# A change to a kernel

A Trainium2 kernel in raw Bass. Each change is traced through the code before it is run; then its result is given, and at the end why.

## The inputs

From the reference program:

~~~python
kernel_name = 'mk_vit_tower_d1_tok_img1024_r4_97afcf'
~~~

The reference program's inputs, by name, type and shape:

~~~text
x: float32 [16, 256, 256, 1]
L0_tok_Wa: float32 [1024, 1]
L0_tok_ba: float32 [1]
L0_tok_Wd1: float32 [3072, 3]
L0_tok_bd1: float32 [3]
L0_tok_Wd2: float32 [12288, 3]
L0_tok_bd2: float32 [3]
L0_tok_Wd3: float32 [49152, 3]
L0_tok_bd3: float32 [3]
L0_attn_W1: float32 [256, 768]
L0_attn_b1: float32 [768]
L0_attn_Wp: float32 [256, 256]
L0_attn_bp: float32 [256]
L0_ffn_Wp1: float32 [256, 128]
L0_ffn_bp1: float32 [128]
L0_ffn_Wp2: float32 [128, 8]
L0_ffn_bp2: float32 [8]
L0_ffn_W1: float32 [8, 256, 512]
L0_ffn_b1: float32 [8, 512]
L0_ffn_W2: float32 [8, 512, 256]
L0_ffn_b2: float32 [8, 256]
L0_ffn_Wo: float32 [256, 256]
L0_ffn_bo: float32 [256]
~~~

## The kernel

This version passes the check below. Parts that the changes do not touch are left out, as marked.

~~~python
from contextlib import ExitStack
import numpy as np
import concourse.bass as bass
from concourse import mybir
F32 = mybir.dt.float32
F32R = mybir.dt.float32r
BF16 = mybir.dt.bfloat16
U32 = mybir.dt.uint32
ALU = mybir.AluOpType
ACT = mybir.ActivationFunctionType
AX = mybir.AxisListType.X
P = 128
B, S, E = 16, 256, 256
H, D = 16, 16
NX, FF, NAV = 8, 512, 128
TT, CH, FT = S // P, E // P, FF // P
EPS = 1e-5
BLK = S // 8
IPT = P // BLK
TILES = B // IPT
UPI = 2
HU = H // UPI
UNITS = B * UPI
GH = 4
SLOTS = 6
KQ = SLOTS * D
KM = KQ + 2
RING = 4
BIG = -1.0e6
# ... lines 30 to 37 stand in the diff
    bounce = nc.dram_tensor("bounce", [RING, 2, 3, P, S], BF16).ap()
    with ExitStack() as ctx:
        def sb(name, shape, dt=F32):
            return ctx.enter_context(nc.sbuf_tensor(name, shape, dt))
        def sem(name):
            return ctx.enter_context(nc.semaphore(name))
        S1 = ctx.enter_context(nc.psum_tensor("S1", [P, 1536], F32))
        S2 = ctx.enter_context(nc.psum_tensor("S2", [P, 1536], F32))
        PO = ctx.enter_context(nc.psum_tensor("PO", [P, 512], F32))
        PM = ctx.enter_context(nc.psum_tensor("PM", [P, 512], F32))
        hN = sb("hN", [P, B * TT, E])
# ... lines 49 to 55 stand in the diff
        ve = sb("ve", [P, 2, TT])
        rstd = sb("rstd", [P, 2, TT])
        xn = sb("xn", [P, 2, TT, E])
        xTH = sb("xTH", [P, 2, CH, S], F32R)
        xTL = sb("xTL", [P, 2, CH, S], F32R)
        idx8 = sb("idx8", [B // 2, 2, 8], U32)
# ... lines 62 to 64 left out
        def sb(name, shape, dt=F32):
            return early.enter_context(nc.sbuf_tensor(name, shape, dt))
        QP = sb("QP", [P, RING, HU, S], BF16)
        KP = sb("KP", [P, RING, HU, S], BF16)
        arena = sb("arena", [P, ARENA])
        cur = [0]
        def carve(n):
            a = arena[:, cur[0]:cur[0] + n]
            cur[0] += n
            return a
        w1H = sb("w1H", [P, CH, 3, E], F32R)
        w1L = sb("w1L", [P, CH, 3, E], F32R)
        w1_sb = QP[:, :, :, :].rearrange("p r h t -> p (r h t)")[:, 0:2 * CH * 3 * E].bitcast(F32).rearrange(
            "p (c o e) -> p c o e", c=CH, o=3)
# ... lines 79 to 82 left out
        QF = sb("QF", [P, 2, 2, S])
        QR = sb("QR", [P, 2, 2, S])
        QB = sb("QB", [P, 2, 2, 3, S], BF16)
        Va = sb("Va", [P, 2, TT, H, D, 2])
        PT = sb("PT", [P, 2, 1536])
        OS = sb("OS", [P, 2, 2, S])
        AU = sb("AU", [P, 2, S])
        SC = sb("SC", [P, 2, S])
        AC = sb("AC", [P, RING, S])
# ... lines 92 to 119 stand in the diff
        wH = late("wH", CH * FF + FT * E)
        wL = late("wL", CH * FF + FT * E)
# ... lines 122 to 128 left out
        cur[0] = 0
        def carve(n):
            a = farena[:, cur[0]:cur[0] + n]
            cur[0] += n
            return a
# ... lines 134 to 155 left out
        gact = carve(B)
        logit = carve(NX)
# ... lines 158 to 182 stand in the diff
        s_rstd = sem("s_rstd")
        s_xn = sem("s_xn")
# ... lines 185 to 188 left out
        s_w1 = sem("s_w1")
        s_d = sem("s_d")
        s_qa = sem("s_qa")
# ... lines 192 to 254 left out
        def need(eng, s, v):
            if not isinstance(v, int) or v > 0:
                eng.wait_ge(s, v)
        def h_row(n, tt):
            return hN[:, bass.ds(n * TT + tt, 1), :].rearrange("p o e -> p (o e)")
        def bcast(ap, shape):
            return ap.to_broadcast(shape)
        FIRST, LAST = -3 * UPI, UNITS + 1
        LOOP0, LOOPS = 4, 5
# ... lines 264 to 270 stand in the diff
                    body(it * 4 + (LOOP0 + k), it * 2 + (LOOP0 + k) // 2, k, it + LOOP0 // RING)
            for u in range(ROUTE0, UNITS - 1):
# ... lines 273 to 276 left out
        def images(eng, body, count, done=0):
# ... lines 278 to 280 left out
            with eng.Fori(max(done // 2, 1), turns) as it:
                for b in range(2):
                    body(it * 2 + b, b, it)
            for n in range(turns * 2, count):
# ... lines 285 to 328 stand in the diff
            return not isinstance(n, int) or 0 <= n < B
        def y_ps(b):
# ... lines 331 to 356 stand in the diff
                    select(u, 0)
                if unit_ok(w):
                    need(pool, s_hi, w + 1)
                    need(pool, s_lo, w - 1)
                    pool.tensor_tensor(QR[:, odd, :, :], QF[:, odd, :, :], QB[:, odd, :, 0, :],
                                       ALU.subtract).then_inc(s_r1, 1)
                if unit_ok(u):
                    select(u, 1)
                if unit_ok(w):
                    need(pool, s_mid, w + 1)
                    pool.tensor_tensor(QB[:, odd, :, 2, :], QR[:, odd, :, :], QB[:, odd, :, 1, :],
                                       ALU.subtract).then_inc(s_lo, 1)
                if not odd and image_ok(n + 3):
                    b = (k // 2 + 3) % 2
                    need(pool, s_stat, (n + 4) * TT)
                    pool.sem_inc(s_turn, 1)
                    pool.tensor_scalar(ve[:, b, :], mv[:, b, :, 1], EPS, None, ALU.add).then_inc(s_dev, 1)
                    need(pool, s_dev, n + 4)
                    pool.tensor_tensor(rstd[:, b, :], ve[:, b, :], half[:, :], ALU.pow).then_inc(s_rstd, 1)
                if odd and image_ok(n + 3):
                    need(pool, s_xn, (n + 4) * TT)
                    for tt in range(TT):
                        a = h_row(n + 3, tt)
                        pool.tensor_tensor(a, a, bp_sb[:, :], ALU.add).then_inc(s_bp, 1)
            def select(u, g):
                need(pool, s_exp, u * 2 + (g + 1))
                pool.sem_inc(s_turn, 1)
                pt = PT[:, g, :]
                for v in (pt[:, 0:1024].rearrange("p (h q) -> p h q", h=GH)[:, :, 0:P],
# ... lines 386 to 432 stand in the diff
                    pool.tensor_tensor(lrstd[0:NR, :], lve[0:NR, :], half[0:NR, 0:1], ALU.pow).then_inc(f_lrs, 1)
            def split_1(n, b):
                need(pool, f_h1, n + 1)
                pool.tensor_tensor(wL[b][:, W1_], WX[b][:, W1_], wH[b][:, W1_], ALU.subtract).then_inc(f_l1, 1)
# ... lines 437 to 473 left out
        def _(sp):
            def need_sp(s, v):
# ... lines 476 to 498 stand in the diff
                    b = (k - 1) % 2
                    need_sp(s_os, u)
                    need_sp(s_ac, u - 2)
                    for c, dst in ((0, AU), (1, SC)):
                        sp.dma_start(dst[:, b, :], OS[c:P:2, b, :, :]).then_inc(s_oc[b], 16)
                if unit_ok(w):
                    r = (k + 3) % RING
                    need_sp(s_scr, (w + 1) * 16)
                    need_sp(s_p2, (w - 3) * 2)
                    for o, dst, plan in ((0, QP, ((0, 0, 3, 3), (3, 0, 2, 2), (5, 0, 1, 1))),
                                         (1, KP, ((0, 0, 1, 3), (3, 1, 1, 2), (5, 2, 1, 1)))):
                        for at, part0, parts, count in plan:
                            src = bounce[r, o, part0:part0 + parts].rearrange("s (d h) t -> (s d) (h t)", h=HU)
                            if parts < count:
# ... lines 513 to 531 stand in the diff
                        sp.dma_start(wp2_sb, wp2).then_inc(f_w, 16)
                        sp.dma_start(bp1_sb, bp1).then_inc(f_w, 16)
                        sp.dma_start(bp2_sb[0:NR, :], bcast(bp2, [NR, NX])).then_inc(f_w, 16)
                    sp.wait_ge(s_h2, (part_ + 1) * NR)
                    i0 = part_ * NR * TT
                    sp.dma_start(lastr[0:NR, :], hN[P - 1:P, i0 + 1:i0 + NR * TT:TT, :]).then_inc(f_last, 16)
# ... lines 538 to 578 left out
            for b in range(2):
                sp.wait_ge(f_out[b], 16 * (B // 2))
        @block.scalar
        def _(act):
# ... lines 583 to 607 stand in the diff
                    exponential(u, 0)
                if unit_ok(w):
                    need(act, s_d, w + 1)
                    need(act, s_lo, w - 1)
                    for o in range(2):
                        nc.scalar.activation(QF[:, odd, o, :], PM[:, o * S:(o + 1) * S], ACT.Identity,
# ... lines 614 to 633 left out
                if odd and image_ok(n + 3):
# ... lines 635 to 637 left out
                    nc.scalar.copy(xTH[:, (k // 2 + 3) % 2, :, :].rearrange("p c t -> p (c t)"),
                                   PM[:, :]).then_inc(s_xh, 1)
            def exponential(u, g):
# ... lines 641 to 649 stand in the diff
                    nc.scalar.activation(gact[:, 0:NR], PM[:, 0:NR], ACT.Gelu, bias=bp1_sb).then_inc(f_gae, 1)
            slots(act, slot, router)
            def ffn_xh(n, b):
                need(act, f_tr, n + 1)
                need(act, f_u, (n - 1) * 2)
                nc.scalar.copy(xH[b], PM[:, :]).then_inc(f_xh, 1)
# ... lines 656 to 716 left out
            ffn(3, 1, 1)
            images(act, ffn, B - 1, done=4)
# ... lines 719 to 828 stand in the diff
                dve.drain()
                for tt in range(TT):
                    dve.bn_aggr(mv[:, b, tt, :], stat[:, b, tt, :]).then_inc(done, 1)
# ... lines 832 to 837 left out
            def slot(u, n, k, lap):
# ... lines 839 to 844 left out
                if unit_ok(u + 1):
# ... lines 846 to 850 left out
                    dve.scalar_tensor_tensor(out=mB[:, b, 1, :], in0=S1[0:TT * HU, 1024:1024 + P], scalar=-1.0,
                                             in1=mB[:, b, 0, :], op0=ALU.mult, op1=ALU.subtract).then_inc(s_ms, 1)
                if unit_ok(v):
                    row_max(v, k + 2, 0)
                if unit_ok(w):
                    need(dve, s_qa, (w + 1) * 2)
# ... lines 857 to 863 stand in the diff
                if unit_ok(v):
                    row_max(v, k + 2, 1)
# ... lines 866 to 895 left out
            def row_max(v, kv, g):
# ... lines 897 to 900 left out
                dve.tensor_reduce(m[:, :, 1],
# ... lines 902 to 908 stand in the diff
                    dve.wait_ge(f_last, 16 * (part_ + 1))
                    if part_ == 0:
# ... lines 911 to 1012 left out
        def _(pe):
            mm = pe.matmul
            def three(out_, w_parts, x_parts, pick_w, pick_x, start, stop):
                (wh, wl), (xh, xl) = w_parts, x_parts
                mm(out_, pick_w(wh), pick_x(xh), start=start, stop=False)
# ... lines 1018 to 1029 stand in the diff
                    need(pe, s_qp[r], (lap + kv // RING + 1) * 96)
                need(pe, s_mx, v * 4 + 2 * g)
                for hh in range(0, GH, 2):
                    dst = S1[:, hh * S:(hh + 2) * S].rearrange("p (h q) -> p h q", h=2)[:, :, P:S]
                    mm(dst, identb[:, :], maskb[:, :].rearrange("p (o k) -> p o k", o=1).to_broadcast([P, 2, P]),
# ... lines 1035 to 1062 left out
            def weighted(u, n, k, g):
# ... lines 1064 to 1068 left out
                for kt in range(TT):
                    for j in range(GH):
# ... lines 1071 to 1073 left out
                        else:
                            dst = PO[32 * j:32 * j + 32, g * S + P:(g + 1) * S]
                            pr = PT[:, g, 1024 + j * P:1024 + (j + 1) * P]
                        ins = mm(dst, vb[:, kt, h, :, :].rearrange("p d c -> p (d c)"), pr,
                                 start=(kt == 0), stop=(kt == 1), skip_group_check=True)
                ins.then_inc(s_pv, 1)
            def pm_free(u, n, odd, step, sem_, count):
                if not isinstance(u, int):
                    return need(pe, sem_, count)
                if u >= UNITS - 1:
                    need(pe, f_xt, 1 if u < UNITS else 2)
# ... lines 1085 to 1091 stand in the diff
                need(pe, s_xt, min(n + 3, B))
            def slot(u, n, k, lap):
# ... lines 1094 to 1143 left out
                if odd and image_ok(n + 3):
                    pm_free(u, n, odd, 3, s_h2, n)
                    need(pe, s_xn, (n + 4) * TT)
                    for c in range(CH):
                        for tt in range(TT):
# ... lines 1149 to 1155 stand in the diff
                    settle(part_, step)
                    for c in range(CH):
                        ins = pe.transpose(PM[:, c * NR:(c + 1) * NR], lastr[0:NR, c * P:(c + 1) * P], ident[0:NR, 0:NR])
                    ins.then_inc(f_lt, 1)
                if step == 3:
                    settle(part_, step)
                    pe.wait_ge(f_lte, part_ + 1)
                    for c in range(CH):
                        ins = mm(PM[:, 0:NR], wp1_sb[:, c * NAV:(c + 1) * NAV], lastT[:, c * NR:(c + 1) * NR],
# ... lines 1165 to 1253 left out
    wd = np.concatenate(fine + [a["L0_tok_Wa"].reshape(BLK, -1)], axis=1)
    bd = np.concatenate([a["L0_tok_bd3"], a["L0_tok_bd2"], a["L0_tok_bd1"], a["L0_tok_ba"]]).reshape(1, 10)
# ... lines 1256 to 1266 left out
    rows = lambda m: m.reshape(-1, P, m.shape[1]).transpose(1, 0, 2).reshape(P, -1)
# ... lines 1268 to 1285 left out
~~~

## The check

Each version is built for the chip and then run in the instruction-level simulator with its race detector on. The run must end, and the outputs must be finite and agree with the reference within bounds. A version can fail by a data race, a semaphore race, a deadlock, NaN or inf, wrong values, a read of memory that it has not written, or a refusal by the build. The simulator fills memory that was never written with NaN and refuses most reads of bytes that still belong to an earlier tile. The race detector takes semaphore waits and drains, with what follows from them, as order. Queue order serves between TensorE's matmuls and transposes, except in the row-tile case below; on another engine it does not order a compute instruction's write after an earlier compute instruction's read, whatever the distance. It also counts as data races, when nothing orders them, two engines on one PSUM bank and 32-partition quadrant, reads included; two matmuls from different row tiles of one tiling mode into one bank and quadrant; and two Pool instructions in which different Q7 cores both read or both write the same 16 partitions, the cores being counted from each operand's start partition. A wait on an engine's compute instruction covers its earlier compute instructions. Most reads of SBUF or PSUM bytes last written under another tensor's name are refused, padding included.

## Change 1, to the kernel above

~~~diff
--- before.py
+++ after.py
@@ -30,8 +30,12 @@
 LVL = ((4, 128), (2, 64), (1, 32))
 LW = [3 * r * c for r, c in LVL]
 WD_OFF = [0, 3 * LW[0], 3 * (LW[0] + LW[1]), 3 * sum(LW)]
-CONSTANTS = 12 + IPT
+CONSTANTS = 21
 WD_W = 3 * sum(LW) + LVL[2][0] * LVL[2][1]
+WD_AT = [0, 3 * LW[0], 3 * (LW[0] + LW[1]), 3 * sum(LW)]
+XC_W = 2 * (128 + 64 + 32)
+NJ, CB = 10, 8
+SYNTH = (2, 2, 2, 3, 3, 4)
 ARENA = 16960
 WX_W = CH * FF + FT * E + FT + CH
 def tower(nc, x, wd, bd, w1, bqk, bv, wp, bp, wp1, bp1, wp2, bp2, wx, wo, bo, out):
@@ -49,7 +53,6 @@
         ident = sb("ident", [P, P])
         identb = sb("identb", [P, P], BF16)
         maskb = sb("maskb", [P, P], BF16)
-        blkones = sb("blkones", [P, P])
         half = sb("half", [P, 2])
         stat = sb("stat", [P, 2, TT, 6])
         mv = sb("mv", [P, 2, TT, 2])
@@ -92,28 +95,31 @@
         mx = sb("mx", [P, 2, TT * HU])
         cur[0] = 0
         flat4 = lambda m: m[:, :, :, :].rearrange("p a b c -> p (a b c)")
-        X = carve(8 * E)
-        ALO = [flat4(QF)] + [carve(2 * r * c) for r, c in LVL[1:]]
-        AHI = [flat4(QR)] + [carve(2 * r * c) for r, c in LVL[1:]]
-        SLO = [AC[:, :, :].rearrange("p a b -> p (a b)")] + [carve(2 * r * c) for r, c in LVL[1:]]
-        SHI = [flat4(OS)] + [carve(2 * r * c) for r, c in LVL[1:]]
-        DT = [carve(n) for n in LW]
-        GT = [carve(n) for n in LW]
-        AA = [carve(r * c) for r, c in LVL]
-        GA = [carve(r * c) for r, c in LVL]
-        RX = carve(8 * E)
-        WD = carve(WD_W)
-        part = carve(10)
-        z = carve(10)
-        ez = carve(10)
-        es = carve(10)
-        zmax = carve(3)
-        zsum = carve(4)
-        zrec = carve(4)
-        wg = carve(10)
-        bdt = carve(10)
-        wscale = carve(10)
+        DETAIL = [carve(9 * w).rearrange("p (j b c) -> p j b c", j=3, b=3) for r, w in LVL]
+        COARSE = carve(32)
+        COMBO = [carve(9 * w).rearrange("p (k j c) -> p k j c", k=3, j=3) for r, w in LVL]
+        ROWS = [carve(2 * TT * P).rearrange("p (h t m) -> p h t m", h=2, t=TT) for _ in LVL]
+        assert cur[0] <= B * XC_W
+        cur[0] = 0
+        XC = carve(B * XC_W).rearrange("p (n k) -> p n k", k=XC_W)
+        WPX = carve(TT * E * NJ)
+        DK = carve(4 * 8 * 3).rearrange("p (m b s) -> p m b s", m=4, b=8)
+        CF = carve(B * 4 * 3).rearrange("p (n m s) -> p n m s", n=B, m=4)
+        G8 = carve(B * 4 * 8).rearrange("p (n m b) -> p n m b", n=B, m=4)
+        GX = [carve(4 * P) for _ in range(2)]
+        MJ = carve(P // 8)
         assert cur[0] <= ARENA
+        Y1S = [OS[:, b, 0, :] for b in range(2)]
+        PROD = PT[:, 0, :].rearrange("p (n m b s) -> p n m b s", n=B, m=4, b=8)
+        qf, qr = flat4(QF), flat4(QR)
+        ONES, DIAG, RED, QS = qf[:, 0:128], qf[:, 128:256], qf[:, 256:272], qf[:, 272:432]
+        MC, PAIR, QUAD = qf[:, 432:440], qf[:, 440:444], qf[:, 444:446]
+        z, ez, wg = (qr[:, i * 160:(i + 1) * 160].rearrange("p (n j) -> p n j", n=B) for i in range(3))
+        zmax = qr[:, 480:528].rearrange("p (n l) -> p n l", n=B)
+        zsum = qr[:, 528:592].rearrange("p (n l) -> p n l", n=B)
+        zrec = qr[:, 592:656].rearrange("p (n l) -> p n l", n=B)
+        coarse = qr[:, 656:704].rearrange("p (n l) -> p n l", n=B)
+        bdt = qr[:, 704:714]
         early.close()
         def late(name, n, dt=F32R):
             return [ctx.enter_context(nc.sbuf_tensor(f"{name}{b}", [P, n], dt))[:, :] for b in range(2)]
@@ -158,25 +164,25 @@
         top8 = carve(NX)
         assert cur[0] <= FARENA
         s_cst = sem("s_cst")
+        s_zero = sem("s_zero")
+        s_rows = sem("s_rows")
+        s_combo = sem("s_combo")
         s_ones = sem("s_ones")
-        s_x = sem("s_x")
-        s_wdc = sem("s_wdc")
-        s_wd = sem("s_wd")
+        s_x = [[sem(f"s_x{tt}{g}") for g in range(4)] for tt in range(TT)]
+        s_wq = [sem(f"s_wq{l}") for l in range(3)]
+        s_bd = sem("s_bd")
         s_wts = sem("s_wts")
-        s_xfree = sem("s_xfree")
-        s_dhi = sem("s_dhi")
-        s_prod = sem("s_prod")
-        s_psum = sem("s_psum")
-        s_slo = sem("s_slo")
-        s_shi = sem("s_shi")
-        s_part = sem("s_part")
+        s_wpx = sem("s_wpx")
+        s_wpa = sem("s_wpa")
+        s_wpv = sem("s_wpv")
+        s_logit = sem("s_logit")
+        s_diag = sem("s_diag")
         s_zps = sem("s_zps")
         s_z = sem("s_z")
         s_ez = sem("s_ez")
-        s_wg = sem("s_wg")
-        s_gate = sem("s_gate")
-        s_recd = sem("s_recd")
-        s_recp = sem("s_recp")
+        s_gx = sem("s_gx")
+        s_y = sem("s_y")
+        s_y1 = sem("s_y1")
         s_h0 = sem("s_h0")
         s_stat = sem("s_stat")
         s_dev = sem("s_dev")
@@ -264,7 +270,7 @@
         ROUTE0 = LOOP0 + 4 * LOOPS
         NR = B // 2
         def slots(eng, body, router):
-            for u in range(FIRST + 3, LOOP0):
+            for u in range(0, LOOP0):
                 body(u, u // 2, u, 0)
             with eng.Fori(0, LOOPS) as it:
                 for k in range(4):
@@ -285,44 +291,36 @@
                 body(n, n % 2, n // 2)
         def nothing(t):
             pass
-        def tiles(eng, gates, synthesis, slot, split=nothing):
-            def first(i):
-                slot(FIRST + i, (FIRST + i) // 2, FIRST + i, 0)
-            gates(0)
-            synthesis(0)
-            with eng.Fori(1, TILES - 1) as t:
-                gates(t)
-                synthesis(t)
+        def prologue(eng, synth, slot):
             eng.wait_ge(s_wts, 16 * 5)
             eng.wait_ge(s_ones, 3)
-            first(0)
-            first(1)
-            split(TILES)
-            gates(TILES - 1)
-            first(2)
-            synthesis(TILES - 1)
-        def first_tile(t):
-            return isinstance(t, int) and t == 0
-        def last_tile(t):
-            return isinstance(t, int) and t == TILES - 1
-        fr, fc = LVL[0]
-        VROWS = 5
-        x3 = X.rearrange("p (r c) -> p r c", r=2 * fr)
-        rx3 = RX.rearrange("p (r c) -> p r c", r=2 * fr)
-        alo3, ahi3, slo3, shi3 = (m.rearrange("p (r c) -> p r c", r=2 * fr) for m in (ALO[0], AHI[0], SLO[0], SHI[0]))
-        d4, g4 = (m.rearrange("p (k r c) -> p k r c", k=3, r=fr) for m in (DT[0], GT[0]))
-        def rows_out(eng, need_eng, t):
-            need_eng(s_recd, t + 1)
-            need_eng(s_recp, t + 1)
-            for i in range(IPT):
-                for tt in range(TT):
-                    p0 = BLK * i + BLK // TT * tt
-                    eng.dma_start(h_row(t * IPT + i, tt),
-                                  RX[p0:p0 + BLK // TT, :].rearrange("p (r e) -> p r e", r=8)).then_inc(s_h0, 16)
-        def columns_merged(eng, r0, r1):
-            lo, hi = slo3[:, r0:r1, :], shi3[:, r0:r1, :]
-            eng.tensor_tensor(rx3[:, r0:r1, 0::2], lo, hi, ALU.add)
-            return eng.tensor_tensor(rx3[:, r0:r1, 1::2], lo, hi, ALU.subtract)
+            n = 0
+            for i, count in enumerate(SYNTH):
+                for m in range(n, n + count):
+                    synth(m)
+                n += count
+                slot(FIRST + i, (FIRST + i) // 2, FIRST + i, 0)
+        hN4 = hN[:, :, :].rearrange("p (n t) e -> p n t e", t=TT)
+        wpx = WPX.rearrange("p (t b j c) -> p t b j c", t=TT, b=E // CB, j=NJ)
+        LEVELS = ((2, 0), (2, 1), (1, 0), (1, 1), (0, 0), (0, 1))
+        def wpx_bank(i):
+            return (S1, S2)[i % 6 // 3][:, i % 3 * 512:(i % 3 + 1) * 512]
+        def wpx_copy(i):
+            tt, (l, var) = i // 6, LEVELS[i % 6]
+            bank = wpx_bank(i)
+            js, w = (3, 3, 4)[l], LVL[l][1]
+            dst = wpx[:, tt, :, 3 * l:3 * l + js, :].rearrange("p b j c -> p j b c")
+            src = bank[:, 0:js * w]
+            if l == 0:
+                return [(dst[:, :, :, var::2], src.rearrange("p (j b c) -> p j b c", j=js, c=4))]
+            if l == 1:
+                src = src.rearrange("p (j b h) -> p j b h", j=js, h=2)
+                return [(dst[:, :, :, 4 * h + 2 * var:4 * h + 2 * var + 2],
+                         src[:, :, :, h:h + 1].to_broadcast([P, js, 32, 2])) for h in range(2)]
+            return [(dst[:, :, :, 4 * var:4 * var + 4],
+                     src.rearrange("p (j b o) -> p j b o", j=js, o=1).to_broadcast([P, js, 32, 4]))]
+        def y_bank(n):
+            return (S2[:, 0:512], S2[:, 512:1024])[n % 2], (S2[:, 1024:1280], PO[:, 0:E])[n % 2]
         def unit_ok(u):
             return not isinstance(u, int) or 0 <= u < UNITS
         def image_ok(n):
@@ -331,26 +329,37 @@
             return (S1 if b == 0 else S2)[:, 1024:1536]
         def g_ps(b, cols):
             return (S1 if b == 0 else S2)[:, cols]
+        def detail(l, rr):
+            r, w = LVL[l]
+            return wd[:, WD_AT[l]:WD_AT[l] + 9 * r * w].rearrange("k (b r c) -> k r b c", b=9, r=r)[:, rr, :, :]
         block = ctx.enter_context(nc.Block())
         @block.gpsimd
         def _(pool):
             pool.memset(ident[:, :], 0.0).then_inc(s_cst, 1)
             pool.memset(identb[:, :], 0.0).then_inc(s_cst, 1)
             pool.memset(maskb[:, :], 0.0).then_inc(s_cst, 1)
-            pool.memset(blkones[:, :], 0.0).then_inc(s_cst, 1)
             pool.memset(half[:, :], -0.5).then_inc(s_cst, 1)
-            for l in range(3):
-                pool.memset(wscale[:, 3 * l:3 * l + 3], 0.25 ** (l + 1)).then_inc(s_cst, 1)
-            pool.memset(wscale[:, 9:10], 0.25 ** 3).then_inc(s_cst, 1)
-            pool.wait_ge(s_cst, 9)
+            pool.wait_ge(s_zero, 3)
+            for l in (2, 1, 0):
+                r, w = LVL[l]
+                for tt in range(TT):
+                    lo = ROWS[l][:, 0, tt, :].rearrange("p (i r e) -> p i r e", i=16, r=r)
+                    for rr in range(r):
+                        v = lo[:, :, rr, :]
+                        pool.affine_select(out=v, in_=v, compare_op=ALU.not_equal, fill=1.0, base=-(BLK * rr + 16 * tt),
+                                           pattern=[[-1, 16], [0, 8 // r]], channel_multiplier=1).then_inc(s_cst, 1)
+            pool.wait_ge(s_cst, 18)
             for m in (ident, identb):
                 pool.affine_select(out=m[:, :], in_=m[:, :], compare_op=ALU.not_equal, fill=1.0, base=0,
                                    pattern=[[-1, P]], channel_multiplier=1).then_inc(s_cst, 1)
             pool.affine_select(out=maskb[:, :], in_=maskb[:, :], compare_op=ALU.is_ge, fill=BIG, base=0,
                                pattern=[[-1, P]], channel_multiplier=1).then_inc(s_cst, 1)
-            for i in range(IPT):
-                pool.wait_ge(s_cst, 12 + i)
-                pool.memset(blkones[BLK * i:BLK * i + BLK, BLK * i:BLK * i + BLK], 1.0).then_inc(s_cst, 1)
+            pool.wait_ge(s_cst, CONSTANTS)
+            pool.memset(KP[KQ:P, 0:2, :, :], 1.0).then_inc(s_ones, 1)
+            pool.wait_ge(s_ones, 1)
+            pool.memset(KP[KQ:P, 2:RING, :, :], 1.0).then_inc(s_ones, 1)
+            pool.wait_ge(s_ones, 2)
+            pool.memset(Va[:, :, :, :, :, 1], 1.0).then_inc(s_ones, 1)
             def slot(u, n, k, lap):
                 w, odd = u + 4, k % 2
                 if unit_ok(u):
@@ -386,47 +395,9 @@
                           pt[:, 1024:1536].rearrange("p (h q) -> p h q", h=GH)):
                     pool.affine_select(out=v, in_=v, compare_op=ALU.is_ge, fill=0.0, base=0,
                                        pattern=[[0, GH], [1, P]], channel_multiplier=-1).then_inc(s_sel, 1)
-            def high_columns(t):
-                need(pool, s_x, (t + 1) * 16)
-                pool.tensor_tensor(ahi3, x3[:, :, 0::2], x3[:, :, 1::2], ALU.subtract).then_inc(s_xfree, 1)
-            def high_details(t):
-                if not first_tile(t):
-                    need(pool, s_gate, t * 10)
-                need(pool, s_xfree, (t + 1) * 2)
-                pool.tensor_tensor(d4[:, 1], ahi3[:, 0::2, :], ahi3[:, 1::2, :], ALU.add).then_inc(s_dhi, 1)
-                pool.tensor_tensor(d4[:, 2], ahi3[:, 0::2, :], ahi3[:, 1::2, :], ALU.subtract).then_inc(s_dhi, 1)
-            def tile_gates(t):
-                need(pool, s_part, t * 4 + 1)
-                need(pool, s_dhi, (t + 1) * 2)
-                w0 = WD_OFF[0] + 2 * LW[0]
-                pool.tensor_tensor(PT[:, 1, 0:LW[0]], DT[0], WD[:, w0:w0 + LW[0]], ALU.mult).then_inc(s_prod, 1)
-            def tile_synthesis(t):
-                if not last_tile(t):
-                    high_columns(t + 1)
-                need(pool, s_gate, t * 10 + 9)
-                pool.tensor_tensor(shi3[:, 0::2, :], g4[:, 1], g4[:, 2], ALU.add).then_inc(s_shi, 1)
-                pool.tensor_tensor(shi3[:, 1::2, :], g4[:, 1], g4[:, 2], ALU.subtract).then_inc(s_shi, 1)
-                need(pool, s_slo, t + 1)
-                need(pool, s_shi, (t + 1) * 2)
-                if not first_tile(t):
-                    need(pool, s_h0, t * (16 * IPT * TT))
-                columns_merged(pool, VROWS, 2 * fr).then_inc(s_recp, 1)
-                if not last_tile(t):
-                    high_details(t + 1)
-            pool.wait_ge(s_cst, CONSTANTS)
-            pool.memset(KP[KQ:P, 0:2, :, :], 1.0).then_inc(s_ones, 1)
-            pool.wait_ge(s_ones, 1)
-            high_columns(0)
-            high_details(0)
-            pool.wait_ge(s_dhi, 2)
-            pool.memset(KP[KQ:P, 2:RING, :, :], 1.0).then_inc(s_ones, 1)
-            pool.wait_ge(s_ones, 2)
-            pool.memset(Va[:, :, :, :, :, 1], 1.0).then_inc(s_ones, 1)
-            pool.wait_ge(s_wd, 16 * (IPT + 1))
-            def split_w1(t):
-                pool.wait_ge(s_w1, 1)
-                pool.tensor_tensor(w1L[:, :, :, :], w1_sb, w1H[:, :, :, :], ALU.subtract).then_inc(s_w1, 1)
-            tiles(pool, tile_gates, tile_synthesis, slot, split_w1)
+            pool.wait_ge(s_w1, 1)
+            pool.tensor_tensor(w1L[:, :, :, :], w1_sb, w1H[:, :, :, :], ALU.subtract).then_inc(s_w1, 1)
+            prologue(pool, nothing, slot)
             def router(part_, step):
                 if step == 1:
                     need(pool, f_lst, part_ + 1)
@@ -476,23 +447,18 @@
                 need(sp, s, v)
                 if not isinstance(v, int):
                     sp.sem_inc(sp_turn, 1)
-            sp.dma_start(X, x[0]).then_inc(s_x, 16)
-            for part_, c0, c1 in ((s_wdc, WD_OFF[1], WD_W), (s_wd, 0, WD_OFF[1])):
-                for i in range(IPT):
-                    sp.dma_start(WD[BLK * i:BLK * i + BLK, c0:c1], wd[:, c0:c1]).then_inc(part_, 16)
-            sp.dma_start(bdt, bcast(bd, [P, 10])).then_inc(s_wd, 16)
-            sp.wait_ge(s_xfree, 2)
-            sp.dma_start(X, x[1]).then_inc(s_x, 16)
+            for rr in range(LVL[0][0]):
+                sp.dma_start(DETAIL[0][BLK * rr:BLK * rr + BLK, :, :, :].rearrange("p j b c -> p (j b) c"),
+                             detail(0, rr)).then_inc(s_wq[0], 16)
+            rows = x.rearrange("a (i b) (r e) -> (a i) (b r) e", i=IPT, r=8).rearrange("n (t p) e -> t p n e", p=P)
+            for tt in range(TT):
+                for g in range(4):
+                    sp.dma_start(hN4[:, 4 * g:4 * g + 4, tt, :], rows[tt][:, 4 * g:4 * g + 4, :]).then_inc(s_x[tt][g], 16)
             sp.dma_start(w1_sb, w1).then_inc(s_wts, 16)
             sp.dma_start(wp_sb[:, :, :], wp).then_inc(s_wts, 16)
             sp.dma_start(bqk_sb[:, :, :], bqk).then_inc(s_wts, 16)
             sp.dma_start(bv_sb[:, :], bcast(bv, [P, E])).then_inc(s_wts, 16)
             sp.dma_start(bp_sb[:, :], bcast(bp, [P, E])).then_inc(s_wts, 16)
-            def tile(t):
-                if not first_tile(t) and not last_tile(t):
-                    need_sp(s_xfree, (t + 1) * 2)
-                    src = x[t + 1] if isinstance(t, int) else x[bass.ds(t + 1, 1)].rearrange("o p c -> (o p) c")
-                    sp.dma_start(X, src).then_inc(s_x, 16)
             def slot(u, n, k, lap):
                 v, w = u + 1, u + 3
                 if unit_ok(u - 1):
@@ -513,19 +479,17 @@
                                 src = bounce[r, o, part0:part0 + 1].rearrange(
                                     "s (d h) t -> s d (h t)", h=HU).to_broadcast([count, D, HU * S])
                             sp.dma_start(dst[at * D:(at + count) * D, r, :, :], src).then_inc(s_qp[r], 16)
-                if isinstance(u, int) and u == -1:
-                    rows_out(sp, need_sp, TILES - 1)
                 w = u + 4
                 if unit_ok(w):
                     need_sp(s_lo, w + 1)
                     need_sp(s_qp[k % RING], (lap + (k + 4) // RING) * 96)
                     sp.dma_start(bounce[k % RING].rearrange("o s p t -> p (o s) t"),
                                  QB[:, k % 2, :, :, :].rearrange("p o s t -> p (o s) t")).then_inc(s_scr, 16)
-            tiles(sp, tile, nothing, slot)
+            prologue(sp, nothing, slot)
             def router(part_, step):
                 if step == 0:
                     if part_ == 0:
-                        sp.wait_ge(s_h0, 16 * B * TT)
+                        sp.wait_ge(s_h0, B)
                         sp.dma_start(wo_sb, wo).then_inc(f_w, 16)
                         sp.dma_start(bo_b, bcast(bo, [P, E])).then_inc(f_w, 16)
                         sp.dma_start(wp1_sb, wp1).then_inc(f_w, 16)
@@ -583,25 +547,25 @@
             def need_act(s, v):
                 need(act, s, v)
                 act.sem_inc(act_turn, 1)
-            dt3, gt3 = ([m[l].rearrange("p (k n) -> p k n", k=3) for l in range(3)] for m in (DT, GT))
-            def tile_gates(t):
-                need(act, s_prod, t + 1)
-                nc.scalar.activation(PT[:, 1, 0:LW[0]], PT[:, 1, 0:LW[0]], ACT.Copy, scale=0.5,
-                                     accum_out=part[:, 2:3]).then_inc(s_psum, 1)
-            def tile_synthesis(t):
-                need(act, s_z, t + 1)
-                nc.scalar.activation(ez, z, ACT.Exp).then_inc(s_ez, 1)
-                need(act, s_wg, t + 1)
-                if not first_tile(t):
-                    need(act, s_recd, t)
-                    need(act, s_shi, t * 2)
-                nc.scalar.activation(GA[2], AA[2], ACT.Copy, scale=wg[:, 9:10]).then_inc(s_gate, 1)
-                for l, kinds in ((2, (0, 1, 2)), (1, (0, 1, 2)), (0, (1, 2, 0))):
-                    for c in kinds:
-                        nc.scalar.activation(gt3[l][:, c, :], dt3[l][:, c, :], ACT.Copy,
-                                             scale=wg[:, 3 * l + c:3 * l + c + 1]).then_inc(s_gate, 1)
-                if not last_tile(t):
-                    rows_out(act, need_act, t)
+            act.dma_start(DETAIL[2][0:BLK, :, :, :].rearrange("p j b c -> p (j b c)"),
+                          wd[:, WD_AT[2]:WD_AT[2] + 9 * 32]).then_inc(s_wq[2], 16)
+            act.dma_start(COARSE[0:BLK, :], wd[:, WD_AT[3]:WD_AT[3] + 32]).then_inc(s_wq[2], 16)
+            for rr in range(LVL[1][0]):
+                act.dma_start(DETAIL[1][BLK * rr:BLK * rr + BLK, :, :, :].rearrange("p j b c -> p (j b) c"),
+                              detail(1, rr)).then_inc(s_wq[1], 16)
+            act.dma_start(bdt, bcast(bd, [P, NJ])).then_inc(s_bd, 16)
+            for i in range(0, 12, 2):
+                act.wait_ge(s_wpx, i + 1)
+                for dst, src in wpx_copy(i):
+                    nc.scalar.activation(dst, src, ACT.Copy, scale=0.5 ** (LEVELS[i % 6][0] + 1)).then_inc(s_wpa, 1)
+            act.wait_ge(s_wts, 16 * 5)
+            nc.scalar.copy(w1H[:, :, :, :], w1_sb).then_inc(s_w1, 1)
+            act.wait_ge(s_z, 1)
+            nc.scalar.activation(ez, z, ACT.Exp).then_inc(s_ez, 1)
+            def synth(n):
+                act.wait_ge(s_y, n + 1)
+                need(act, s_h0, n - 1)
+                nc.scalar.copy(Y1S[n % 2], y_bank(n)[1]).then_inc(s_y1, 1)
             def slot(u, n, k, lap):
                 w, odd = u + 4, k % 2
                 if unit_ok(u):
@@ -641,9 +605,7 @@
                 need(act, s_p2, u * 2 + (g + 1))
                 need(act, s_pv, u * 2 + (g - 1))
                 nc.scalar.activation(PT[:, g, :], S2[:, :], ACT.Exp, scale=float(D) ** -0.5).then_inc(s_exp, 1)
-            def split_w1(t):
-                nc.scalar.copy(w1H[:, :, :, :], w1_sb).then_inc(s_w1, 1)
-            tiles(act, tile_gates, tile_synthesis, slot, split_w1)
+            prologue(act, synth, slot)
             def router(part_, step):
                 if step == 3:
                     need(act, f_ga, part_ + 1)
@@ -719,110 +681,116 @@
         @block.vector
         def _(dve):
             tt_ = dve.tensor_tensor
-            def analysis(l):
-                r, c = LVL[l]
-                s, lo, hi = (m.rearrange("p (r c) -> p r c", r=2 * r) for m in (AA[l - 1], ALO[l], AHI[l]))
-                d = DT[l].rearrange("p (k r c) -> p k r c", k=3, r=r)
-                a = AA[l].rearrange("p (r c) -> p r c", r=r)
-                tt_(lo, s[:, :, 0::2], s[:, :, 1::2], ALU.add)
-                tt_(hi, s[:, :, 0::2], s[:, :, 1::2], ALU.subtract)
+            for l in (2, 1, 0):
+                dve.memset(ROWS[l][:, 0, :, :], 0.0).then_inc(s_zero, 1)
+            dve.memset(ONES, 1.0)
+            dve.memset(DK, 0.0)
+            dve.memset(CF, 0.0)
+            for l, count in ((2, 2), (1, 2), (0, 4)):
+                k = BLK * LVL[l][0]
+                dve.wait_ge(s_wq[l], 16 * count)
+                d, m = DETAIL[l][0:k], COMBO[l][0:k]
+                tt_(m[:, 0], d[:, :, 0, :], d[:, :, 2, :], ALU.add)
+                tt_(m[:, 1], d[:, :, 0, :], d[:, :, 2, :], ALU.subtract)
+                dve.tensor_scalar(m[:, 2], d[:, :, 1, :], -1.0, None, ALU.mult)
                 dve.drain()
-                tt_(a, lo[:, 0::2, :], lo[:, 1::2, :], ALU.add)
-                tt_(d[:, 0], lo[:, 0::2, :], lo[:, 1::2, :], ALU.subtract)
-                tt_(d[:, 1], hi[:, 0::2, :], hi[:, 1::2, :], ALU.add)
-                tt_(d[:, 2], hi[:, 0::2, :], hi[:, 1::2, :], ALU.subtract)
+                dve.sem_inc(s_combo, 1)
+                if l == 2:
+                    dve.wait_ge(s_cst, CONSTANTS)
+                lo, hi = (ROWS[l][:, h, :, :].rearrange("p t (i s e) -> p (t i) s e", s=2, e=4 >> (2 - l)) for h in range(2))
+                dve.tensor_copy(hi[:, :, 0, :], lo[:, :, 0, :])
+                dve.tensor_scalar(hi[:, :, 1, :], lo[:, :, 1, :], -1.0, None, ALU.mult)
                 dve.drain()
-            def synthesis(l):
-                r, c = LVL[l]
-                s, lo, hi = (m.rearrange("p (r c) -> p r c", r=2 * r) for m in (GA[l - 1], SLO[l], SHI[l]))
-                d = GT[l].rearrange("p (k r c) -> p k r c", k=3, r=r)
-                a = GA[l].rearrange("p (r c) -> p r c", r=r)
-                tt_(lo[:, 0::2, :], a, d[:, 0], ALU.add)
-                tt_(lo[:, 1::2, :], a, d[:, 0], ALU.subtract)
-                tt_(hi[:, 0::2, :], d[:, 1], d[:, 2], ALU.add)
-                tt_(hi[:, 1::2, :], d[:, 1], d[:, 2], ALU.subtract)
+                dve.sem_inc(s_rows, 1)
+            dve.tensor_reduce(MJ, ident[:, :].rearrange("p (i b) -> p i b", b=8), AX, ALU.add)
+            dve.tensor_reduce(MC, ident[:, :].rearrange("p (i b) -> p b i", b=8), AX, ALU.add)
+            dve.drain()
+            tt_(PAIR, MC[:, 0::2], MC[:, 1::2], ALU.add)
+            dve.drain()
+            tt_(QUAD, PAIR[:, 0::2], PAIR[:, 1::2], ALU.add)
+            dve.drain()
+            means = [MC.rearrange("p (i o) -> p i o", o=1),
+                     PAIR.rearrange("p (i o) -> p i o", o=1).to_broadcast([P, 4, 2]),
+                     QUAD.rearrange("p (i o) -> p i o", o=1).to_broadcast([P, 2, 4]),
+                     ONES[:, 0:1].rearrange("p (i o) -> p i o", o=1).to_broadcast([P, 1, 8])]
+            for m, s, j in ((0, 0, 0), (0, 2, 1), (1, 0, 0), (1, 1, 1), (1, 2, 2),
+                            (2, 0, 1), (2, 1, 2), (2, 2, 3), (3, 0, 2), (3, 1, 3)):
+                dve.tensor_scalar(DK[:, m, :, s].rearrange("p (i e) -> p i e", e=2 ** j), means[j], 0.5 ** (m + j), None,
+                                  ALU.mult)
+            for i in range(1, 12, 2):
+                dve.wait_ge(s_wpx, i + 1)
+                for dst, src in wpx_copy(i):
+                    dve.tensor_scalar(dst, src, 0.5 ** (LEVELS[i % 6][0] + 1), None, ALU.mult).then_inc(s_wpv, 1)
+            for g in range(4):
+                for tt in range(TT):
+                    dve.wait_ge(s_x[tt][g], 16)
+                n4 = slice(4 * g, 4 * g + 4)
+                c1 = XC[:, n4, 0:256]
+                c2 = XC[:, n4, 256:384]
+                c3 = XC[:, n4, 384:448]
+                tt_(c1.rearrange("p n (t c) -> p n t c", t=TT), hN4[:, n4, :, 0::2], hN4[:, n4, :, 1::2], ALU.add)
                 dve.drain()
-                tt_(s[:, :, 0::2], lo, hi, ALU.add)
-                tt_(s[:, :, 1::2], lo, hi, ALU.subtract)
+                tt_(c2, c1[:, :, 0::2], c1[:, :, 1::2], ALU.add)
                 dve.drain()
-            def low_columns(t):
-                need(dve, s_x, (t + 1) * 16)
-                tt_(alo3, x3[:, :, 0::2], x3[:, :, 1::2], ALU.add).then_inc(s_xfree, 1)
-            def low_details(t):
+                tt_(c3, c2[:, :, 0::2], c2[:, :, 1::2], ALU.add)
+            dve.wait_ge(s_logit, 1)
+            nk = NJ * CB
+            tt_(DIAG[0:nk, :].rearrange("p (n c) -> p n c", c=CB), PO[0:nk, 0:B * CB].rearrange("p (n c) -> p n c", c=CB),
+                MC[0:nk, :].rearrange("p (o c) -> p o c", o=1).to_broadcast([nk, B, CB]), ALU.mult)
+            dve.drain()
+            dve.tensor_reduce(RED[0:nk, :], DIAG[0:nk, :].rearrange("p (n c) -> p n c", c=CB), AX, ALU.add)
+            dve.drain()
+            tt_(QS[0:nk, :].rearrange("p (n j) -> p n j", n=B),
+                RED[0:nk, :].rearrange("p (n o) -> p n o", o=1).to_broadcast([nk, B, NJ]),
+                MJ[0:nk, 0:NJ].rearrange("p (o j) -> p o j", o=1).to_broadcast([nk, B, NJ]), ALU.mult).then_inc(s_diag, 1)
+            dve.wait_ge(s_bd, 16)
+            dve.wait_ge(s_zps, 1)
+            tt_(z, PM[:, 0:B * NJ].rearrange("p (n j) -> p n j", n=B),
+                bdt.rearrange("p (o j) -> p o j", o=1).to_broadcast([P, B, NJ]), ALU.add)
+            dve.drain()
+            z4, ez4, wg4 = (m[:, :, 0:9].rearrange("p n (l c) -> p n l c", l=3) for m in (z, ez, wg))
+            spread = lambda m: m[:, :, 0:3].rearrange("p n (l o) -> p n l o", o=1).to_broadcast([P, B, 3, 3])
+            dve.tensor_reduce(zmax, z4, AX, ALU.max)
+            dve.tensor_scalar(z[:, :, 9], z[:, :, 9], -1.0, None, ALU.mult)
+            dve.drain()
+            tt_(z4, z4, spread(zmax), ALU.subtract).then_inc(s_z, 1)
+            dve.wait_ge(s_ez, 1)
+            dve.tensor_reduce(zsum[:, :, 0:3], ez4, AX, ALU.add)
+            dve.tensor_scalar(zsum[:, :, 3], ez[:, :, 9], 1.0, None, ALU.add)
+            dve.drain()
+            dve.reciprocal(zrec, zsum)
+            dve.drain()
+            tt_(wg4, ez4, spread(zrec), ALU.mult)
+            dve.tensor_copy(wg[:, :, 9], zrec[:, :, 3])
+            dve.drain()
+            tt_(CF[:, :, 1:4, 0], wg4[:, :, :, 0], wg4[:, :, :, 2], ALU.subtract)
+            tt_(CF[:, :, 0:3, 2], wg4[:, :, :, 1], wg4[:, :, :, 2], ALU.subtract)
+            dve.tensor_copy(CF[:, :, 0, 0], wg4[:, :, 0, 2])
+            tt_(coarse[:, :, 0:2], wg4[:, :, 1:3, 2], wg4[:, :, 0:2, 1], ALU.subtract)
+            tt_(coarse[:, :, 2], wg[:, :, 9], wg4[:, :, 2, 1], ALU.subtract)
+            dve.drain()
+            tt_(CF[:, :, 1:4, 1], coarse, CF[:, :, 1:4, 0], ALU.subtract)
+            dve.drain()
+            for m in range(4):
+                tt_(PROD[:, :, m, :, :], CF[:, :, m:m + 1, :].to_broadcast([P, B, 8, 3]),
+                    DK[:, m:m + 1, :, :].to_broadcast([P, B, 8, 3]), ALU.mult)
+            dve.drain()
+            dve.tensor_reduce(G8, PROD, AX, ALU.add)
+            dve.drain()
+            def expand(n):
+                need(dve, s_y, n - 1)
+                tt_(GX[n % 2].rearrange("p (m i b) -> p m i b", m=4, b=8),
+                    G8[:, n, :, :].rearrange("p m (o b) -> p m o b", o=1).to_broadcast([P, 4, 16, 8]),
+                    MJ.rearrange("p (x i o) -> p x i o", x=1, o=1).to_broadcast([P, 4, 16, 8]), ALU.mult).then_inc(s_gx, 1)
+            def synth(n):
+                if n + 1 < B:
+                    expand(n + 1)
+                dve.wait_ge(s_y, n + 1)
+                dve.wait_ge(s_y1, n + 1)
+                tt_(hN[:, n * TT:(n + 1) * TT, :].rearrange("p t (c e) -> p (t c) e", e=2),
+                    y_bank(n)[0].rearrange("p (c e) -> p c e", e=2),
+                    Y1S[n % 2].rearrange("p (c o) -> p c o", o=1).to_broadcast([P, E, 2]), ALU.add).then_inc(s_h0, 1)
                 dve.drain()
-                if not first_tile(t):
-                    need(dve, s_gate, t * 10)
-                tt_(AA[0].rearrange("p (r c) -> p r c", r=fr), alo3[:, 0::2, :], alo3[:, 1::2, :], ALU.add)
-                tt_(d4[:, 0], alo3[:, 0::2, :], alo3[:, 1::2, :], ALU.subtract)
-                dve.drain()
-                dve.sem_inc(s_part, 1)
-            scrap = {(0, 0): PT[:, 0, :], (0, 1): S1[:, :]}
-            for l, bank in ((1, S2[:, :]), (2, PO[:, :])):
-                for j in range(3):
-                    scrap[l, j] = bank[:, j * LW[l]:(j + 1) * LW[l]]
-            def tile_gates(t):
-                analysis(1)
-                analysis(2)
-                na = LVL[2][0] * LVL[2][1]
-                if first_tile(t):
-                    dve.wait_ge(s_wdc, 16 * IPT)
-                if not first_tile(t):
-                    need(dve, s_zps, t)
-                dve.tensor_tensor_reduce(PO[:, 3 * LW[2]:3 * LW[2] + na], AA[2], WD[:, WD_OFF[3]:WD_OFF[3] + na], 0.125,
-                                         0.0, ALU.mult, ALU.add, part[:, 9:10]).then_inc(s_part, 1)
-                for l, j in ((2, 0), (2, 1), (2, 2), (1, 0), (1, 1), (1, 2), (0, 0), (0, 1)):
-                    w0 = WD_OFF[l] + j * LW[l]
-                    if l == 0:
-                        if first_tile(t):
-                            dve.wait_ge(s_wd, 16 * (IPT + 1))
-                        need(dve, s_dhi, (t + 1) * 2)
-                    ins = dve.tensor_tensor_reduce(scrap[l, j], DT[l], WD[:, w0:w0 + LW[l]], 0.5 ** (l + 1), 0.0,
-                                                   ALU.mult, ALU.add, part[:, 3 * l + j:3 * l + j + 1])
-                dve.drain()
-                dve.sem_inc(s_part, 2)
-            def tile_synthesis(t):
-                need(dve, s_zps, t + 1)
-                tt_(z, PM[:, 0:10], bdt, ALU.add)
-                dve.drain()
-                z3 = z[:, 0:9].rearrange("p (l c) -> p l c", l=3)
-                dve.tensor_reduce(zmax, z3, AX, ALU.max)
-                dve.tensor_scalar(z[:, 9:10], z[:, 9:10], -1.0, None, ALU.mult)
-                dve.drain()
-                tt_(z3, z3, zmax.rearrange("p (l o) -> p l o", o=1).to_broadcast([P, 3, 3]),
-                    ALU.subtract).then_inc(s_z, 1)
-                need(dve, s_ez, t + 1)
-                dve.tensor_reduce(zsum[:, 0:3], ez[:, 0:9].rearrange("p (l c) -> p l c", l=3), AX, ALU.add)
-                dve.tensor_scalar(zsum[:, 3:4], ez[:, 9:10], 1.0, None, ALU.add)
-                tt_(es[:, 0:9], ez[:, 0:9], wscale[:, 0:9], ALU.mult)
-                dve.drain()
-                dve.reciprocal(zrec, zsum)
-                dve.drain()
-                tt_(wg[:, 0:9].rearrange("p (l c) -> p l c", l=3), es[:, 0:9].rearrange("p (l c) -> p l c", l=3),
-                    zrec[:, 0:3].rearrange("p (l o) -> p l o", o=1).to_broadcast([P, 3, 3]), ALU.mult)
-                tt_(wg[:, 9:10], zrec[:, 3:4], wscale[:, 9:10], ALU.mult)
-                dve.drain()
-                dve.sem_inc(s_wg, 1)
-                if not last_tile(t):
-                    low_columns(t + 1)
-                need(dve, s_gate, t * 10 + 4)
-                synthesis(2)
-                need(dve, s_gate, t * 10 + 7)
-                synthesis(1)
-                need(dve, s_gate, t * 10 + 10)
-                a = GA[0].rearrange("p (r c) -> p r c", r=fr)
-                tt_(slo3[:, 0::2, :], a, g4[:, 0], ALU.add)
-                tt_(slo3[:, 1::2, :], a, g4[:, 0], ALU.subtract)
-                dve.drain()
-                dve.sem_inc(s_slo, 1)
-                if not last_tile(t):
-                    low_details(t + 1)
-                need(dve, s_shi, (t + 1) * 2)
-                if not first_tile(t):
-                    need(dve, s_h0, t * (16 * IPT * TT))
-                columns_merged(dve, 0, VROWS).then_inc(s_recd, 1)
-            low_columns(0)
-            low_details(0)
-            dve.wait_ge(s_cst, CONSTANTS)
             def ln_stat(n, b, done):
                 for tt in range(TT):
                     dve.bn_stats(stat[:, b, tt, :], h_row(n, tt))
@@ -857,7 +825,6 @@
                     need(dve, s_scr, (w - 1) * 16)
                     dve.tensor_copy(QB[:, odd, :, 0, :], QF[:, odd, :, :]).then_inc(s_hi, 1)
                 if not odd and image_ok(n + 3):
-                    dve.wait_ge(s_h0, 16 * TT * IPT * ((n + 3) // IPT + 1 if isinstance(n, int) else TILES))
                     ln_stat(n + 3, b3, s_stat)
                 if odd and image_ok(n + 3):
                     ln_apply(n + 3, b3, s_rstd, s_tr, n + 2, s_xn)
@@ -902,7 +869,8 @@
                                   S1[:, 0:1024].rearrange("p (h q) -> p h q", h=GH), AX, ALU.max).then_inc(s_mx, 1)
                 dve.tensor_reduce(m[:, :, 0],
                                   S1[:, 1024:1536].rearrange("p (h q) -> p h q", h=GH), AX, ALU.max).then_inc(s_mx, 1)
-            tiles(dve, tile_gates, tile_synthesis, slot)
+            expand(0)
+            prologue(dve, synth, slot)
             def router(part_, step):
                 lr = lastr[0:NR, :]
                 if step == 1:
@@ -1018,12 +986,45 @@
                 mm(out_, pick_w(wh), pick_x(xl), start=False, stop=False)
                 return mm(out_, pick_w(wl), pick_x(xh), start=False, stop=stop)
             pe.wait_ge(s_cst, CONSTANTS)
-            def tile(t):
-                if last_tile(t):
-                    pe.wait_ge(s_qa, 2)
-                need(pe, s_part, (t + 1) * 4)
-                need(pe, s_psum, t + 1)
-                mm(PM[:, 0:10], blkones[:, :], part, start=True, stop=True).then_inc(s_zps, 1)
+            for i in range(12):
+                tt, (l, var) = i // 6, LEVELS[i % 6]
+                bank, w, k = wpx_bank(i), LVL[l][1], BLK * LVL[l][0]
+                pe.wait_ge(s_combo, 3 - l)
+                pe.wait_ge(s_rows, 3 - l)
+                if i >= 6:
+                    pe.wait_ge((s_wpa, s_wpv)[i % 2], (1, 3, 4)[(i - 6) // 2])
+                out_ = bank[:, 0:3 * w].rearrange("p (j c) -> p j c", j=3)
+                mm(out_, ROWS[l][0:k, 1, tt, :], COMBO[l][0:k, var], start=True, stop=False)
+                low = COMBO[l][0:k, 2] if var else DETAIL[l][0:k, :, 1, :]
+                ins = mm(out_, ROWS[l][0:k, 0, tt, :], low, start=False, stop=True)
+                if l == 2:
+                    ins = mm(bank[:, 96:128], ROWS[l][0:k, 0, tt, :], COARSE[0:k, :], start=True, stop=True)
+                ins.then_inc(s_wpx, 1)
+            nk = NJ * CB
+            for tt in range(TT):
+                pe.wait_ge(s_wpa, 4 * (tt + 1))
+                pe.wait_ge(s_wpv, 4 * (tt + 1))
+                for g in range(4):
+                    pe.wait_ge(s_x[tt][g], 16)
+                for c in range(E // CB):
+                    ins = mm(PO[0:nk, 0:B * CB], wpx[:, tt, c, :, :].rearrange("p j c -> p (j c)"),
+                             hN4[:, :, tt, c * CB:(c + 1) * CB], start=(tt == 0 and c == 0),
+                             stop=(tt == TT - 1 and c == E // CB - 1))
+            ins.then_inc(s_logit, 1)
+            pe.wait_ge(s_diag, 1)
+            mm(PM[:, 0:B * NJ], ONES[0:nk, :], QS[0:nk, :], start=True, stop=True).then_inc(s_zps, 1)
+            def synth(n):
+                y0, y1 = y_bank(n)
+                gx = GX[n % 2]
+                pe.wait_ge(s_gx, n + 1)
+                need(pe, s_h0, n - 1)
+                for tt in range(TT):
+                    mm(y0[:, tt * E:(tt + 1) * E], gx[:, 0:P], h_row(n, tt), start=True, stop=True)
+                mm(y1, gx[:, P:2 * P], XC[:, n, 0:256], start=True, stop=False)
+                mm(y1, gx[:, 2 * P:3 * P], XC[:, n, 256:384].rearrange("p (c o) -> p c o", o=1).to_broadcast([P, 128, 2]),
+                   start=False, stop=False)
+                mm(y1, gx[:, 3 * P:4 * P], XC[:, n, 384:448].rearrange("p (c o) -> p c o", o=1).to_broadcast([P, 64, 4]),
+                   start=False, stop=True).then_inc(s_y, 1)
             def scores_max(v, kv, lap, g):
                 r = kv % RING
                 if g == 0:
@@ -1085,7 +1086,7 @@
                 if u > ROUTE0 + 2:
                     need(pe, (f_lte, f_gae, f_lge)[min(u - ROUTE0 - 3, 2)], 1)
                 if u < 0:
-                    need(pe, s_z, TILES if u > FIRST + 2 else TILES - 1)
+                    need(pe, s_z, 1)
                 need(pe, s_qa, 2 * min(u + 4 + (step > 0), UNITS))
                 need(pe, s_va, min(n + 1 + (odd or step > 2), B))
                 need(pe, s_h2, min(n - 1 + (odd and step > 2), B))
@@ -1149,7 +1150,7 @@
                             ins = pe.transpose(PM[:, c * S + tt * P:c * S + (tt + 1) * P],
                                                xn[:, (k // 2 + 3) % 2, tt, c * P:(c + 1) * P], ident[:, :])
                     ins.then_inc(s_tr, 1)
-            tiles(pe, nothing, tile, slot)
+            prologue(pe, synth, slot)
             def router(part_, step):
                 if step == 2:
                     pe.wait_ge(f_ln, part_ + 1)
~~~

### Trace

1. Hunks in diff order.
- Constants: CONSTANTS becomes 21; WD_AT, XC_W = 448, NJ = 10, CB = 8 and SYNTH = (2,2,2,3,3,4) are added.
- `blkones` goes.
- The arena is carved twice from column 0. OS, PT, QF and QR lend space to Y1S, PROD, ONES, DIAG, z, wg and others.
- Semaphores are exchanged; `slots` starts at 0.
- `prologue`, `wpx_bank`, `wpx_copy` and `y_bank` replace `tiles`.
- Pool: ROWS selects, then ones, then w1L.
- SP/ACT: DETAIL, COARSE and x loads; ACT copies wpx and Y1S.
- DVE: COMBO, ROWS, DK, XC, gates, CF, G8, GX, merging into hN; the s_h0 wait before `ln_stat` goes.
- PE: 12 wpx groups, 64 logit matmuls, one z matmul, five matmuls per image; `pm_free` waits s_z 1.

2. Space. First carving: 2016 + 32 + 2016 + 3·512 = 5600, within 7168. Second: 7168 + 5120 + 96 + 192 + 512 + 1024 + 16 = 14128, within 16960. WPX starts at 7168, clear of the first carving; XC lies on it. Could DVE write XC while PE still reads ROWS? The last trip of `for i in range(1, 12, 2)` waits s_wpx 12, PE's last wpx matmul. That orders it.

3. s_cst. Four memsets, then selects of 2·1 + 2·2 + 2·4 = 14, give 18, matching `pool.wait_ge(s_cst, 18)`. Three more make 21. KP starts at partition 96, so its Q7 cores differ from those of the previous Pool instructions. `pool.wait_ge(s_cst, CONSTANTS)` before it and `pool.wait_ge(s_ones, 2)` before Va separate them. DVE's ROWS zeros come first through s_zero 3.

4. Loads. s_wq expects 2, 2 and 4 DMAs: DETAIL[2] plus COARSE, two rows of level 1, four of level 0. Each wait takes the full total, so no partial sum can satisfy it. Each x DMA owns a semaphore. The `x` rearrangement merges adjacent strides: token = 8b + r, image = 4a + i, for [4,128,2048].

5. wpx banks. i = 0..2 use S1, 3..5 S2, and 6..11 repeat. ACT copies even i and DVE odd i. Copies per i are 1, 2, 1 on each engine, so reuse at i = 6, 8, 10 needs s_wpa 1, 3, 4; i = 7, 9, 11 needs the same s_wpv. `(1, 3, 4)[(i - 6) // 2]` says that. Logits wait 4 then 8. Concurrent readers and PE are on different banks. For l = 2, the COARSE matmul's start clears bits in a bank whose first group is already finished, and nothing accumulates afterwards.

6. Are the weights right? An even column gets rowsign·(d0+d2) + d1, an odd column rowsign·(d0−d2) − d1; COMBO 0, 1 and 2 and, for the even column's d1, DETAIL, with hi and lo ROWS, give both. A select hits p = 32rr + 16tt + i, the DETAIL partition for that block. Column positions are 2c+var, 4h+2var+{0,1} and 4var+o. The scale is 0.5**(l+1), 0.125 for coarse, as before.

7. Logits. PO[0:80, 128] holds (j,c') against (n,c). MC keeps p%8 = c, RED sums, MJ spreads by p//8 = j, and ONES sums 80 rows into PM[:, 160]. Every DVE step that reads a predecessor has a drain between. bdt has s_bd. z[9] is negated, so zrec[3] is the sigmoid.

8. Synthesis algebra. The coefficient of row mean R_i and column mean C_m needs: C0 with R0: w[0,2]; R_{m-1}: w0−w2 of level m−1; R_{m+1}: w1−w2 of level m; R_m: w[m,2] − w1 − w0 + w2, with wg9 at m = 3. CF slots 0, 2 and 1 match these, and DK places s at row levels (0,-,1), (0,1,2), (1,2,3), (2,3,-). Empty slots were set to zero by memset. The scale 0.5**(m+j) normalises both sums.

9. Per-image rotation. n = 0: `expand(0)` gives s_gx 1; PE writes S2 banks 0 and 2; s_y 1; ACT copies and s_y1 1; DVE merges and s_h0 1. n = 2: PE and ACT need s_h0 1, so image 0's bank and Y1S are free. For n = 8, DVE first runs `expand(9)`, needing s_y 8, so image 7 has finished with GX[1]. n = 15: no expand; PE and ACT need s_h0 14. Image n+1 uses the other y0 bank and PO in place of S2 bank 2, so no bank is shared. y0's second start clears bits, but nothing accumulates there; y1 has its own bank.

10. Do slots collide with synthesis? Six slots are u = −6..−1; image 0's statistics run at u = −6 after images 0 and 1, and synth ends with `dve.drain()`, so removing the s_h0 wait leaves same-engine order. By u = −2 ten plus two images are done. row_max takes v = u + 2, so S1 is wanted at u = −2, and synthesis uses only S2 and PO. Exponential and weighted work are for u ≥ 0. PE's unseen slot lines 1094 to 1143 could place second scores at u = −1, but all 16 synths precede that slot, and unit 0's mB comes from DVE after image 15. Every engine keeps one slot/synth order, so no cycle shows.

11. Borrowed buffers. QF and QR are first rewritten at u = −4; PE's data for that come after it waited s_gx, which follows DVE's last use of wg and coarse. OS and PT return at u ≥ 0. PM: s_z 1 follows DVE's read and a drain. w1_sb is read by ACT after s_wts and by Pool after s_w1 1. Late tensors: SP waits s_h0 16, which follows s_y 16 and s_y1 16.

12. Operand rules. All DVE SBUF pairs that the change adds start at partition 0, and each takes one PSUM input at most. Elementwise operands have up to three free dims. The G8 reduce has four: [16,4,8,3]; the SBUF page speaks of the ISA's 4-D layout, which accommodates it. Some matmuls pair a 2-D output with a 3-D moving view of equal size, such as 256 with [128,2]. The Trainium skill does not say whether the builder objects. Row groups all start at 0, so no different row tiles meet in one bank.

13. Weighing. Nothing found breaks order, counts or algebra. The riskiest new access is XC over ROWS, COMBO and DETAIL, closed by DVE's wait on s_wpx 12. The remaining doubts are the shape check in the builder, unseen PE slot lines, and rounding before routing. The forecast is a pass.

Verdict before the run: it passes the check (chance of passing: 77 in 100).

### Result

The version passed the check. It also gave the right result on a Trainium2 chip.

## Why change 1 passed

A near version failed with a data race:

~~~text
RaceCondition: Serialization hazard (Pool instruction with Q7 core 6 writing SBUF partitions 96-111 then Pool instruction with Q7 core 0 writing SBUF partitions 96-111): the earlier instruction is Pool instruction #26 and engine Pool is only synchronized with Pool instructions through #23 when the current instruction issues; two Q7 cores both reading, or both writing, the same 16 SBUF partitions at the same time can corrupt data and hang the Pool engine (seen on trn2 hardware). Make the Pool engine wait for the earlier instruction's completion before it issues the current one.
Earlier instruction:
[cut]
~~~

From that version to this one:

~~~diff
--- before.py
+++ after.py
@@ -355,6 +355,9 @@
             pool.affine_select(out=maskb[:, :], in_=maskb[:, :], compare_op=ALU.is_ge, fill=BIG, base=0,
                                pattern=[[-1, P]], channel_multiplier=1).then_inc(s_cst, 1)
+            pool.wait_ge(s_cst, CONSTANTS)
             pool.memset(KP[KQ:P, 0:2, :, :], 1.0).then_inc(s_ones, 1)
+            pool.wait_ge(s_ones, 1)
             pool.memset(KP[KQ:P, 2:RING, :, :], 1.0).then_inc(s_ones, 1)
+            pool.wait_ge(s_ones, 2)
             pool.memset(Va[:, :, :, :, :, 1], 1.0).then_inc(s_ones, 1)
             def slot(u, n, k, lap):
~~~

The place most easily broken is Pool's move from the mask setup to the constant ones. `KP[KQ:P, 0:2, :, :]` starts at partition KQ = 6·16 = 96. The check counts Q7 cores from the operand's start partition, so core 0 writes 96-111. The `affine_select`s on `ident`, `identb` and `maskb` start at 0, so core 6 writes 96-111 there. Pool's program order does not hold these cores apart, as the GPSIMD page says in the Trainium skill.

`pool.wait_ge(s_cst, CONSTANTS)` keeps it right: 4 memsets, 14 ROWS selects and 3 mask selects make 21, so it covers the last mask select. The near version lacks that line. Its message says Pool was synchronized through #23 while #26 was the earlier instruction. `pool.wait_ge(s_cst, 18)` covers the ROWS selects, and three more selects lead to #26, so the pair is likely the `maskb` select and the first KP memset.

`pool.wait_ge(s_ones, 2)` keeps the same hazard from the Va memset, which starts at 0 after KP's. The two KP memsets share a start partition, so this rule does not require `pool.wait_ge(s_ones, 1)`. Dropping either of these alone is not run.

The trace in hindsight. The forecast was right. Step 3 decided it: it noted that KP starts at 96, that its cores differ from those of the earlier Pool instructions, and named the waits before KP and Va. Its count of 18 and then 21 recounts correctly, as do the 5600 and 14128 columns of step 2, the 1, 3, 4 of step 5 and the rotation of step 9. The pass settles, for this kernel, step 12's doubt about 2-D outputs with 3-D moving views and the four-free-dimension reduce, and step 13's doubt about rounding. Step 10 rested partly on left-out PE and `row_max` slot lines, and step 11 partly on left-out slot lines for OS and PT.

To carry over. When Pool instructions are reordered or regrouped, check each pair whose operands, both read or both written, start at different partitions but cover the same ones: a wait that covers the earlier instruction's completion, or an explicit drain, must stand between them.
